# A change to a kernel

A Trainium2 kernel in Tile for eight cores. Each change is traced through the code before it is run; then its result is given, and at the end why.

## The inputs

From the reference program:

~~~python
kernel_name = 'mk_sandwich_d1_jaxref_r4_9d045a'
~~~

The reference program's inputs, by name, type and shape, before any split over the cores:

~~~text
L0_attn_x: bfloat16 [8, 1024, 256]
L0_attn_W_in: bfloat16 [1024, 256]
L0_attn_conv_w: bfloat16 [512, 1, 4]
L0_attn_conv_b: bfloat16 [512]
L0_attn_Wx: bfloat16 [96, 512]
L0_attn_Wdt: bfloat16 [512, 64]
L0_attn_b_dt: bfloat16 [512]
L0_attn_A_log: bfloat16 [512, 16]
L0_attn_Dp: bfloat16 [512]
L0_attn_conv_w_b: bfloat16 [512, 1, 4]
L0_attn_conv_b_b: bfloat16 [512]
L0_attn_Wx_b: bfloat16 [96, 512]
L0_attn_Wdt_b: bfloat16 [512, 64]
L0_attn_b_dt_b: bfloat16 [512]
L0_attn_A_log_b: bfloat16 [512, 16]
L0_attn_Dp_b: bfloat16 [512]
L0_attn_W_out: bfloat16 [256, 512]
L0_ffn_router_w: bfloat16 [256, 8]
L0_ffn_router_b: bfloat16 [8]
L0_ffn_sw1: bfloat16 [256, 512]
L0_ffn_sb1: bfloat16 [512]
L0_ffn_sw2: bfloat16 [512, 256]
L0_ffn_sb2: bfloat16 [256]
L0_ffn_rw1: bfloat16 [8, 256, 512]
L0_ffn_rb1: bfloat16 [8, 512]
L0_ffn_rw2: bfloat16 [8, 512, 256]
L0_ffn_rb2: bfloat16 [8, 256]
~~~

## The kernel

This version passes the check below.

~~~python
import concourse.tile as tile
import concourse.bass as bass
from concourse.bass import AP
from concourse import mybir
F32 = mybir.dt.float32
BF = mybir.dt.bfloat16
I32 = mybir.dt.int32
ACT = mybir.ActivationFunctionType
OP = mybir.AluOpType
ENG = mybir.EngineType
T, D, ED, EB, N, E, H = 1024, 256, 512, 4, 16, 8, 512
HF = 512
SEGS = [(0, 0, 512), (1, 512, 512), (0, 512, 256), (1, 256, 256), (0, 768, 256), (1, 0, 256)]
EPS = 1e-5
def input_shard_spec():
    return {"L0_attn_x": (("core_a", "core_b", "hbm"), None, None)}
def kernel(tc: tile.TileContext, ins: dict, outs: list) -> None:
    nc = tc.nc
    V, S, G, PE, SP = nc.vector, nc.scalar, nc.gpsimd, nc.tensor, nc.sync
    i = {k[3:]: v for k, v in ins.items()}
    out = outs[0]
    import contextlib
    ctx = contextlib.ExitStack()
    with ctx:
        cst = ctx.enter_context(tc.sbuf_pool(name="cst", bufs=1))
        wk = ctx.enter_context(tc.sbuf_pool(name="wk", bufs=2))
        dr = ctx.enter_context(tc.tile_pool(name="dr", bufs=1, space=bass.MemoryType.DRAM))
        ps = ctx.enter_context(tc.psum_pool(name="ps", bufs=1))
        ovp = ctx.enter_context(tc.sbuf_pool(name="ov", bufs=1))
        ov_at = [0]
        class Ov:
            def tile(self, shape, dt, name):
                n = 2 if dt == BF else 4
                for v in shape[1:]:
                    n *= v
                o = ov_at[0]
                ov_at[0] = o + (n + 31) // 32 * 32
                return ovp.tile(list(shape), dt, name=name, offset=o)
        ov = Ov()
        def mt(name="m", dt=F32, shape=(128, 512)):
            return ps.tile(list(shape), dt, name=name, tag="m", bufs=3)
        ident = cst.tile([128, 128], BF, name="ident")
        G.memset(ident[:], 1.0)
        G.affine_select(out=ident[:], in_=ident[:], compare_op=OP.is_equal, fill=0.0, base=0,
                        pattern=[[-1, 128]], channel_multiplier=1)
        xs = cst.tile([128, 8, 256], BF, name="xs")
        xr = i["attn_x"][0].rearrange("(a p) d -> p a d", p=128)
        SP.dma_start(out=xs[:, 0:4, :], in_=xr[:, 0:4, :])
        wi_raw = ov.tile([128, 8, 256], BF, name="wi_raw")
        wir = i["attn_W_in"].rearrange("(a p) d -> p a d", p=128)
        S.dma_start(out=wi_raw[:, 0:4, :], in_=wir[:, 0:4, :])
        SP.dma_start(out=xs[:, 4:8, :], in_=xr[:, 4:8, :])
        cw, cb, wx_raw, wdt_raw, bdt, alog, dp = [], [], [], [], [], [], []
        for d in range(2):
            sfx = "_b" if d else ""
            q = SP if d == 0 else S
            t = cst.tile([128, 4, 4], BF, name=f"cw{d}")
            q.dma_start(out=t[:], in_=i["attn_conv_w" + sfx].rearrange("(a p) o k -> p a (o k)", p=128))
            cw.append(t)
            t = cst.tile([128, 4], BF, name=f"cb{d}")
            q.dma_start(out=t[:], in_=i["attn_conv_b" + sfx].rearrange("(a p) -> p a", p=128))
            cb.append(t)
            t = ov.tile([96, 512], BF, name=f"wxr{d}")
            q.dma_start(out=t[:], in_=i["attn_Wx" + sfx][:, :])
            wx_raw.append(t)
            t = ov.tile([128, 4, 64], BF, name=f"wdtr{d}")
            q.dma_start(out=t[:], in_=i["attn_Wdt" + sfx].rearrange("(a p) r -> p a r", p=128))
            wdt_raw.append(t)
            t = cst.tile([128, 4], BF, name=f"bdt{d}")
            q.dma_start(out=t[:], in_=i["attn_b_dt" + sfx].rearrange("(a p) -> p a", p=128))
            bdt.append(t)
            t = cst.tile([128, 4, 16], BF, name=f"alog{d}")
            q.dma_start(out=t[:], in_=i["attn_A_log" + sfx].rearrange("(a p) n -> p a n", p=128))
            alog.append(t)
            t = cst.tile([128, 4], BF, name=f"dp{d}")
            q.dma_start(out=t[:], in_=i["attn_Dp" + sfx].rearrange("(a p) -> p a", p=128))
            dp.append(t)
        S.dma_start(out=wi_raw[:, 4:8, :], in_=wir[:, 4:8, :])
        wo_raw = ov.tile([128, 2, 512], BF, name="wo_raw")
        S.dma_start(out=wo_raw[:], in_=i["attn_W_out"].rearrange("(a p) e -> p a e", p=128))
        zz = cst.tile([128, 128], BF, name="zz")
        V.memset(zz[:], 0.0)
        zd = [dr.tile([128, 16, 128], BF, name=f"zd{k}") for k in range(4)]
        for k in range(4):
            SP.dma_start(out=zd[k][:], in_=zz[:].unsqueeze(1).to_broadcast([128, 16, 128]))
        cdr = [dr.tile([16, T], BF, name=f"cdr{d}") for d in range(2)]
        fw = {}
        rwt = cst.tile([128, 2, 8], BF, name="rwt")
        brow1 = cst.tile([128, 512], BF, name="brow1")
        brow2 = cst.tile([128, 256], BF, name="brow2")
        browr = cst.tile([128, 8], BF, name="browr")
        def load_ffn():
            w1 = fw["w1"] = ovp.tile([128, 9, 2, 512], BF, name="w1", offset=0)
            w2 = fw["w2"] = ovp.tile([128, 9, 4, 256], BF, name="w2", offset=9 * 2048)
            for t in (brow1, brow2, browr):
                V.memset(t[:], 0.0)
            for e in range(8):
                SP.dma_start(out=w1[:, e], in_=i["ffn_rw1"][e].rearrange("(k p) h -> p k h", p=128))
                SP.dma_start(out=w2[:, e], in_=i["ffn_rw2"][e].rearrange("(k p) h -> p k h", p=128))
            SP.dma_start(out=w1[:, 8], in_=i["ffn_sw1"].rearrange("(k p) h -> p k h", p=128))
            SP.dma_start(out=w2[:, 8], in_=i["ffn_sw2"].rearrange("(k p) h -> p k h", p=128))
            SP.dma_start(out=rwt[:], in_=i["ffn_router_w"].rearrange("(k p) h -> p k h", p=128))
            SP.dma_start(out=brow1[0:8, :], in_=i["ffn_rb1"][:, :])
            SP.dma_start(out=brow1[8:9, :], in_=i["ffn_sb1"][:].unsqueeze(0))
            SP.dma_start(out=brow2[0:8, :], in_=i["ffn_rb2"][:, :])
            SP.dma_start(out=brow2[8:9, :], in_=i["ffn_sb2"][:].unsqueeze(0))
            SP.dma_start(out=browr[0:1, :], in_=i["ffn_router_b"][:].unsqueeze(0))
        def rsqrt(var_ap, k, nm):
            ve = wk.tile([128, k], F32, name=f"ve_{nm}")
            y = wk.tile([128, k], F32, name=f"ry_{nm}")
            t = wk.tile([128, k], F32, name=f"rt_{nm}")
            V.tensor_scalar(ve[:], var_ap, EPS, None, OP.add)
            V.tensor_scalar(y[:].bitcast(I32), ve[:].bitcast(I32), -0.5, 1597463007.0, OP.mult, OP.add)
            for _ in range(3):
                V.scalar_tensor_tensor(t[:], y[:], -0.5, ve[:], OP.mult, OP.mult)
                V.tensor_tensor(t[:], t[:], y[:], OP.mult)
                V.scalar_tensor_tensor(y[:], t[:], 1.5, y[:], OP.add, OP.mult)
            return y
        def meanvar(aps, nm):
            k = len(aps)
            mv = wk.tile([128, k, 2], F32, name=f"mv_{nm}")
            for j, ap in enumerate(aps):
                st = wk.tile([128, 6], F32, name=f"st_{nm}")
                V.bn_stats(st[:], ap)
                V.bn_aggr(mv[:, j, :], st[:])
            return mv
        wiT = ov.tile([128, 2, 1024], BF, name="wiT")
        wxT = [ov.tile([128, 4, 96], BF, name=f"wxT{d}") for d in range(2)]
        wdtT = [ov.tile([64, 512], BF, name=f"wdtT{d}") for d in range(2)]
        woT = cst.tile([128, 4, 256], BF, name="woT")
        def tr_win(half):
            p = mt("ptr", BF, (128, 2, 4, 128))
            for m in range(4):
                for k in range(2):
                    PE.transpose(p[:, k, m, :], wi_raw[:, half * 4 + m, k * 128:(k + 1) * 128], ident[:])
            V.tensor_copy(wiT[:, :, half * 512:(half + 1) * 512], p[:].rearrange("p k m c -> p k (m c)"))
        def tr_wx(d):
            p = mt("ptr", BF, (128, 4, 96))
            for k in range(4):
                PE.transpose(p[:, k, :], wx_raw[d][:, k * 128:(k + 1) * 128], ident[0:96, 0:96])
            V.tensor_copy(wxT[d][:, :, 0:64], p[:, :, 0:64])
            V.tensor_copy(wxT[d][:, :, 64:80], p[:, :, 80:96])
            V.tensor_copy(wxT[d][:, :, 80:96], p[:, :, 64:80])
            p2 = mt("ptr", BF, (64, 4, 128))
            for k in range(4):
                PE.transpose(p2[:, k, :], wdt_raw[d][:, k, :], ident[:])
            V.tensor_copy(wdtT[d][:], p2[:].rearrange("p k c -> p (k c)"))
        def tr_wo():
            p = mt("ptr", BF, (128, 4, 2, 128))
            for a in range(2):
                for k in range(4):
                    PE.transpose(p[:, k, a, :], wo_raw[:, a, k * 128:(k + 1) * 128], ident[:])
            S.mul(woT[:], p[:].rearrange("p k a c -> p k (a c)"), 0.5)
        xnT = ov.tile([128, 2, T], BF, name="xnT")
        xfp = ov.tile([128, 4, T + 6], BF, name="xfp")
        sz = cst.tile([128, 4, T], BF, name="sz")
        V.memset(xfp[:, :, 0:3], 0.0)
        V.memset(xfp[:, :, T + 3:T + 6], 0.0)
        def ln1(half):
            mv = meanvar([xs[:, half * 4 + j, :] for j in range(4)], "h")
            rs = rsqrt(mv[:, :, 1], 4, "h")
            nm = wk.tile([128, 4], F32, name="nm_h")
            V.scalar_tensor_tensor(nm[:], mv[:, :, 0], -1.0, rs[:], OP.mult, OP.mult)
            p = mt("ptr", BF, (128, 2, 512))
            for j in range(4):
                xn = wk.tile([128, 256], BF, name="xn", bufs=3)
                V.tensor_scalar(xn[:], xs[:, half * 4 + j, :], rs[:, j:j + 1], nm[:, j:j + 1], OP.mult, OP.add)
                for k in range(2):
                    PE.transpose(p[:, k, j * 128:(j + 1) * 128], xn[:, k * 128:(k + 1) * 128], ident[:])
            S.copy(xnT[:, :, half * HF:(half + 1) * HF], p[:])
        def inproj(m, half):
            p = mt("pin")
            for k in range(2):
                PE.matmul(p[:], wiT[:, k, m * 128:(m + 1) * 128], xnT[:, k, half * HF:(half + 1) * HF],
                          start=(k == 0), stop=(k == 1))
            return p
        def inproj_x(half):
            for m in range(4):
                p = inproj(m, half)
                (V.tensor_copy if m % 2 else S.copy)(xfp[:, m, 3 + half * HF:3 + (half + 1) * HF], p[:])
        def inproj_z(half):
            for m in range(4):
                p = inproj(4 + m, half)
                S.activation(sz[:, m, half * HF:(half + 1) * HF], p[:], ACT.Silu)
        cd = [ov.tile([128, 4, 4, 128], BF, name=f"cd{d}") for d in range(2)]
        dd = cst.tile([128, 2, 4, 128], BF, name="dd")
        negA = [cst.tile([128, 4, 16], F32, name=f"negA{d}") for d in range(2)]
        def mk_diag(d):
            eng = V if d == 0 else G
            for b in range(4):
                for k in range(4):
                    eng.tensor_tensor(cd[d][:, b, k, :], ident[:], cw[d][:, b, k:k + 1].to_broadcast([128, 128]), OP.mult)
            for b in range(4):
                G.tensor_tensor(dd[:, d, b, :], ident[:], dp[d][:, b:b + 1].to_broadcast([128, 128]), OP.mult)
            S.activation(negA[d][:], alog[d][:], ACT.Exp)
            V.tensor_scalar(negA[d][:], negA[d][:], -1.0, None, OP.mult)
        xc = [cst.tile([128, 4, T], BF, name=f"xc{d}") for d in range(2)]
        dl = {}
        uT = {}
        bdg = {}
        def head(d, half):
            hs = slice(half * HF, (half + 1) * HF)
            for b in range(4):
                p = mt("pconv")
                for k in range(4):
                    o = half * HF + (k if d == 0 else 6 - k)
                    PE.matmul(p[:], cd[d][:, b, k, :], xfp[:, b, o:o + HF], start=(k == 0), stop=(k == 3))
                S.activation(xc[d][:, b, hs], p[:], ACT.Silu, bias=cb[d][:, b:b + 1])
                yield
            p = mt("pdbc", F32, (80, 512))
            for k in range(4):
                PE.matmul(p[:], wxT[d][:, k, 0:80], xc[d][:, k, hs], start=(k == 0), stop=(k == 3))
            pb = mt("pB", F32, (128, 4, 16))
            for tb in range(4):
                for k in range(4):
                    PE.matmul(pb[:, tb, :], xc[d][:, k, half * HF + tb * 128: half * HF + (tb + 1) * 128],
                              wxT[d][:, k, 80:96], start=(k == 0), stop=(k == 3))
            drT = wk.tile([80, 512], BF, name="drT")
            S.copy(drT[:], p[:])
            bt = wk.tile([128, 4, 16], BF, name="bt")
            V.tensor_copy(bt[:], pb[:])
            yield
            SP.dma_start(out=cdr[d][:, hs], in_=drT[64:80, :])
            for tb in range(4):
                z = zd[tb]
                ap = z[:]
                dg = AP(tensor=ap.tensor, offset=ap.offset, ap=[[16 * 128 + 1, 128], [128, 16], [1, 1]])
                SP.dma_start(out=dg, in_=bt[:, tb, :].unsqueeze(2))
                bd = wk.tile([128, 16, 128], BF, name="bdg", bufs=8)
                SP.dma_start(out=bd[:], in_=z[:])
                bdg[(d, half * 4 + tb)] = bd
            yield
            dlt = wk.tile([128, 4, HF], BF, name="dl", bufs=3)
            dl[(d, half)] = dlt
            for b in range(4):
                p = mt("pdt")
                PE.matmul(p[:], wdtT[d][:, b * 128:(b + 1) * 128], drT[0:64, :], start=True, stop=True)
                S.activation(dlt[:, b, :], p[:], ACT.Softplus, bias=bdt[d][:, b:b + 1])
                yield
            us = []
            for b in range(4):
                u = wk.tile([128, 512], BF, name="u", bufs=4)
                V.tensor_tensor(u[:], dlt[:, b, :], xc[d][:, b, hs], OP.mult)
                us.append(u)
            for tb in range(4):
                p = mt("puT", BF, (128, 512))
                for b in range(4):
                    PE.transpose(p[:, b * 128:(b + 1) * 128], us[b][:, tb * 128:(tb + 1) * 128], ident[:])
                ut = wk.tile([128, 512], BF, name="uT", bufs=12)
                uT[(d, half * 4 + tb)] = ut
                V.tensor_copy(ut[:], p[:])
                yield
        hc = [cst.tile([128, 4, 16], F32, name=f"hc{d}") for d in range(2)]
        groups = []
        for si, (d, t0, TC) in enumerate(SEGS):
            nper = 1024 // TC
            for b in range(4):
                for g in range(16 // nper):
                    groups.append((si, d, t0, TC, b, g, nper))
        NG = len(groups)
        st = [dict() for _ in range(NG)]
        yps = {}
        ygs = {}
        seen = [False, False]
        def dma_c(n):
            si, d, t0, TC, b, g, nper = groups[n]
            c = wk.tile([128, nper, TC], BF, name="crep", bufs=5)
            SP.dma_start(out=c[:], in_=cdr[d][g * nper:(g + 1) * nper, t0:t0 + TC].unsqueeze(0).to_broadcast([128, nper, TC]))
            st[n]["c"] = c
        def exps(n):
            si, d, t0, TC, b, g, nper = groups[n]
            a = wk.tile([128, nper, TC], BF, name="dA", bufs=6)
            for j in range(nper):
                k = g * nper + j
                S.activation(a[:, j, :], dl[(d, t0 // HF)][:, b, t0 % HF:t0 % HF + TC], ACT.Exp, scale=negA[d][:, b, k:k + 1])
            st[n]["a"] = a
        def bx(n):
            si, d, t0, TC, b, g, nper = groups[n]
            p = ps.tile([128, nper, TC], F32, name="bx", tag="bx", bufs=2)
            nb = max(1, 512 // TC)
            for q in range(nper // nb):
                for tb in range(TC // 128):
                    gt = t0 // 128 + tb
                    PE.matmul(p[:, q * nb:(q + 1) * nb, tb * 128:(tb + 1) * 128],
                              uT[(d, gt)][:, b * 128:(b + 1) * 128],
                              bdg[(d, gt)][:, g * nper + q * nb: g * nper + (q + 1) * nb, :],
                              start=True, stop=True)
            st[n]["bx"] = p
        def scan(n):
            si, d, t0, TC, b, g, nper = groups[n]
            a, p = st[n]["a"], st[n]["bx"]
            h = wk.tile([128, nper, TC], BF, name="h", bufs=4)
            first = si < 2
            for j in range(nper):
                k = g * nper + j
                sl = (slice(None), j, slice(None)) if d == 0 else (slice(None), j, slice(None, None, -1))
                ini = 0.0 if first else hc[d][:, b, k:k + 1]
                V.tensor_tensor_scan(h[sl], a[sl], p[sl], ini, OP.mult, OP.add)
            if si < 4:
                e = TC - 1 if d == 0 else 0
                V.tensor_copy(hc[d][:, b, g * nper:(g + 1) * nper], h[:, :, e])
            st[n]["h"] = h
        def cmul(n):
            si, d, t0, TC, b, g, nper = groups[n]
            gg = wk.tile([128, nper, TC], BF, name="G", bufs=4)
            G.tensor_tensor(gg[:], st[n]["h"][:], st[n]["c"][:], OP.mult)
            st[n]["g"] = gg
        def nsum(n):
            si, d, t0, TC, b, g, nper = groups[n]
            second = si >= 2
            if g == 0:
                yp = ps.tile([128, TC], F32, name="yp", tag="y", bufs=1)
                yps[(si, b)] = yp
                PE.matmul(yp[:], dd[:, d, b, :], xc[d][:, b, t0:t0 + TC], start=True, stop=False)
                if second:
                    PE.matmul(yp[:], ident[:], xc[1 - d][:, b, t0:t0 + TC], start=False, stop=False)
            yp = yps[(si, b)]
            last = (g + 1) * nper == 16
            for j in range(nper):
                PE.matmul(yp[:], ident[:], st[n]["g"][:, j, :], start=False, stop=(last and j == nper - 1))
            st[n].clear()
            if last:
                if not second:
                    S.copy(xc[d][:, b, t0:t0 + TC], yp[:])
                else:
                    if b == 0:
                        ygs[si] = wk.tile([128, 4, 256], BF, name="yg")
                    V.tensor_tensor(ygs[si][:, b, :], yp[:], sz[:, b, t0:t0 + TC], OP.mult)
        def ffn(si):
            d, t0, TC = SEGS[si]
            yg = ygs[si]
            pa = mt("pa", F32, (128, 2, 256))
            for tb in range(2):
                for k in range(4):
                    PE.matmul(pa[:, tb, :], yg[:, k, tb * 128:(tb + 1) * 128], woT[:, k, :], start=(k == 0), stop=(k == 3))
            yield
            mv = meanvar([pa[:, tb, :] for tb in range(2)], "a")
            rs = rsqrt(mv[:, :, 1], 2, "a")
            nm = wk.tile([128, 2], F32, name="nm_a")
            V.scalar_tensor_tensor(nm[:], mv[:, :, 0], -1.0, rs[:], OP.mult, OP.mult)
            yield
            x1 = wk.tile([128, 2, 256], F32, name="x1")
            for tb in range(2):
                V.scalar_tensor_tensor(x1[:, tb, :], pa[:, tb, :], rs[:, tb:tb + 1], xs[:, t0 // 128 + tb, :], OP.mult, OP.add)
            mv2 = meanvar([x1[:, tb, :] for tb in range(2)], "b")
            rs2 = rsqrt(mv2[:, :, 1], 2, "b")
            nm2 = wk.tile([128, 2], F32, name="nm_b")
            V.scalar_tensor_tensor(nm2[:], mv2[:, :, 0], -1.0, rs2[:], OP.mult, OP.mult)
            yield
            pt = mt("pt", BF, (128, 2, 256))
            xT = wk.tile([128, 2, 256], BF, name="xT")
            for tb in range(2):
                xn2 = wk.tile([128, 256], BF, name="xn2")
                S.activation(xn2[:], x1[:, tb, :], ACT.Identity, scale=rs2[:, tb:tb + 1], bias=nm2[:, tb:tb + 1])
                for k in range(2):
                    PE.transpose(pt[:, k, tb * 128:(tb + 1) * 128], xn2[:, k * 128:(k + 1) * 128], ident[:])
            S.copy(xT[:], pt[:])
            yield
            pr = mt("pr", F32, (128, 2, 8))
            for tb in range(2):
                for k in range(2):
                    PE.matmul(pr[:, tb, :], xT[:, k, tb * 128:(tb + 1) * 128], rwt[:, k, :], start=(k == 0), stop=False)
                PE.matmul(pr[:, tb, :], ident[:, 0:1].to_broadcast([128, 128]), browr[:], start=False, stop=True)
            lg = wk.tile([128, 2, 8], F32, name="lg")
            V.tensor_copy(lg[:], pr[:])
            top = wk.tile([128, 2, 8], F32, name="top")
            ex = wk.tile([128, 2, 8], F32, name="ex")
            sm = wk.tile([128, 2], F32, name="sm")
            nmx = wk.tile([128, 2], F32, name="nmx")
            w = wk.tile([128, 2, 8], F32, name="w")
            for tb in range(2):
                V.max(top[:, tb, :], lg[:, tb, :])
            V.tensor_scalar(nmx[:], top[:, :, 0], -1.0, None, OP.mult)
            for tb in range(2):
                S.activation(ex[:, tb, :], lg[:, tb, :], ACT.Exp, bias=nmx[:, tb:tb + 1], accum_out=sm[:, tb:tb + 1])
            yield
            V.reciprocal(sm[:], sm[:])
            for tb in range(2):
                V.scalar_tensor_tensor(w[:, tb, :], lg[:, tb, :], top[:, tb, 1:2], ex[:, tb, :], OP.is_ge, OP.mult)
                V.tensor_scalar(w[:, tb, :], w[:, tb, :], sm[:, tb:tb + 1], None, OP.mult)
            yield
            acc = wk.tile([128, 2, 256], F32, name="acc")
            order = [8] + list(range(8))
            hh = {}
            def up(e):
                h1 = wk.tile([128, 4, 256], BF, name="h1", bufs=2)
                for hp in range(2):
                    p = mt("pu", F32, (128, 2, 256))
                    for q in range(2):
                        hb = hp * 2 + q
                        for k in range(2):
                            PE.matmul(p[:, q, :], fw["w1"][:, e, k, hb * 128:(hb + 1) * 128], xT[:, k, :], start=(k == 0), stop=False)
                        PE.matmul(p[:, q, :], brow1[:, hb * 128:(hb + 1) * 128], ident[:, e:e + 1].to_broadcast([128, 256]), start=False, stop=True)
                    S.activation(h1[:, hp * 2:hp * 2 + 2, :], p[:], ACT.Gelu)
                hh[e] = h1
            def down(e):
                h1 = hh.pop(e)
                p = mt("po", F32, (128, 2, 256))
                for tb in range(2):
                    for hb in range(4):
                        PE.matmul(p[:, tb, :], h1[:, hb, tb * 128:(tb + 1) * 128], fw["w2"][:, e, hb, :], start=(hb == 0), stop=False)
                    PE.matmul(p[:, tb, :], ident[:, e:e + 1].to_broadcast([128, 128]), brow2[:], start=False, stop=True)
                if e == 8:
                    S.copy(acc[:], p[:])
                else:
                    for tb in range(2):
                        V.scalar_tensor_tensor(acc[:, tb, :], p[:, tb, :], w[:, tb, e:e + 1], acc[:, tb, :], OP.mult, OP.add)
            for n, e in enumerate(order):
                up(e)
                if n >= 1:
                    down(order[n - 1])
                yield
            down(order[-1])
            mv3 = meanvar([acc[:, tb, :] for tb in range(2)], "c")
            rs3 = rsqrt(mv3[:, :, 1], 2, "c")
            nm3 = wk.tile([128, 2], F32, name="nm_c")
            V.scalar_tensor_tensor(nm3[:], mv3[:, :, 0], -1.0, rs3[:], OP.mult, OP.mult)
            V.tensor_tensor(nm3[:], nm3[:], nm[:], OP.add)
            mine = wk.tile([128, 2, 256], BF, name="mine")
            for tb in range(2):
                o1 = wk.tile([128, 256], F32, name="o1")
                V.scalar_tensor_tensor(o1[:], acc[:, tb, :], rs3[:, tb:tb + 1], x1[:, tb, :], OP.mult, OP.add)
                S.activation(mine[:, tb, :], o1[:], ACT.Identity, bias=nm3[:, tb:tb + 1])
            yield
            every = wk.tile([128, 8, 512], BF, name="every", bufs=1)
            with tc.collective(replica_groups=[list(range(8))], shared_outs=[every[:]], sems=1) as cc:
                (recv,) = cc.sems
                inc = cc.remote_dma_broadcast_einops(every[:], mine[:].rearrange("p a d -> p (a d)"), remote_sem=recv, repeat="R p f -> S p R f")
                cc.wait_inc(recv, inc, acquire=[every[:]])
            for tb in range(2):
                SP.dma_start(out=out[:, t0 + tb * 128:t0 + (tb + 1) * 128, :].rearrange("r p d -> p r d"),
                             in_=every[:].rearrange("p r (a d) -> p r a d", a=2)[:, :, tb, :])
            yield
        def drain(g):
            for _ in g:
                pass
        tr_win(0)
        ln1(0)
        mk_diag(0)
        inproj_x(0)
        tr_wx(0)
        ln1(1)
        inproj_x(1)
        drain(head(0, 0))
        tr_win(1)
        mk_diag(1)
        tr_wx(1)
        def rest():
            yield from head(1, 1)
            inproj_z(0)
            yield
            inproj_z(1)
            yield
            tr_wo()
            yield
        def rest2():
            yield from head(0, 1)
            yield from head(1, 0)
            load_ffn()
            yield
        import collections
        bg = collections.deque()
        bg.append((rest(), 26))
        LAG_C, LAG_A, LAG_B = 4, 3, 1
        LAG_S = 3
        credit = 0.0
        for n in range(-LAG_C, NG + LAG_S):
            if 0 <= n < NG:
                si, d, t0, TC, b, g, nper = groups[n]
                if b == 0 and g == 0:
                    if si == 1:
                        bg.append((rest2(), 26))
            if bg:
                it, steps = bg[0]
                for _ in range(1):
                    try:
                        next(it)
                    except StopIteration:
                        bg.popleft()
                        break
            k = n + LAG_C
            if 0 <= k < NG:
                dma_c(k)
            k = n + LAG_A
            if 0 <= k < NG:
                exps(k)
            k = n + LAG_B
            if 0 <= k < NG:
                bx(k)
            if 0 <= n < NG:
                scan(n)
                cmul(n)
            k = n - LAG_S
            if 0 <= k < NG:
                nsum(k)
                si, d, t0, TC, b, g, nper = groups[k]
                if si >= 2 and b == 3 and (g + 1) * nper == 16:
                    bg.append((ffn(si), 16))
        while bg:
            drain(bg.popleft()[0])
~~~

## The check

Each version is built for the chip and then run in the instruction-level simulator with its race detector on. The run must end, and the outputs must be finite and agree with the reference within bounds. A version can fail by a data race, a semaphore race, a deadlock, NaN or inf, wrong values, a read of memory that it has not written, or a refusal by the build. The simulator fills memory that was never written with NaN and refuses most reads of bytes that still belong to an earlier tile. Tile gives a tile its slot at its first write; tiles of one tag take their slots in the order in which the code first writes them, while other ready work may be reordered; a deadlock over slots is found when the kernel is built. The race detector takes semaphore waits and drains, with what follows from them, as order. Queue order serves between TensorE's matmuls and transposes, except in the row-tile case below; on another engine it does not order a compute instruction's write after an earlier compute instruction's read, whatever the distance. It also counts as data races, when nothing orders them, two engines on one PSUM bank and 32-partition quadrant, reads included; two matmuls from different row tiles of one tiling mode into one bank and quadrant; and two Pool instructions in which different Q7 cores both read or both write the same 16 partitions, the cores being counted from each operand's start partition. A wait on an engine's compute instruction covers its earlier compute instructions. Most reads of SBUF or PSUM bytes last written under another tensor's name are refused, padding included.

## Change 1, to the kernel above

~~~diff
--- before.py
+++ after.py
@@ -105,17 +105,16 @@
             SP.dma_start(out=brow2[0:8, :], in_=i["ffn_rb2"][:, :])
             SP.dma_start(out=brow2[8:9, :], in_=i["ffn_sb2"][:].unsqueeze(0))
             SP.dma_start(out=browr[0:1, :], in_=i["ffn_router_b"][:].unsqueeze(0))
+        epsc = cst.tile([128, 1], F32, name="epsc")
+        V.memset(epsc[:], EPS)
         def rsqrt(var_ap, k, nm):
-            ve = wk.tile([128, k], F32, name=f"ve_{nm}")
+            t = wk.tile([128, k], F32, name=f"rt_{nm}")
             y = wk.tile([128, k], F32, name=f"ry_{nm}")
-            t = wk.tile([128, k], F32, name=f"rt_{nm}")
-            V.tensor_scalar(ve[:], var_ap, EPS, None, OP.add)
-            V.tensor_scalar(y[:].bitcast(I32), ve[:].bitcast(I32), -0.5, 1597463007.0, OP.mult, OP.add)
-            for _ in range(3):
-                V.scalar_tensor_tensor(t[:], y[:], -0.5, ve[:], OP.mult, OP.mult)
-                V.tensor_tensor(t[:], t[:], y[:], OP.mult)
-                V.scalar_tensor_tensor(y[:], t[:], 1.5, y[:], OP.add, OP.mult)
+            S.activation(t[:], var_ap, ACT.Ln, bias=epsc[:])
+            S.activation(y[:], t[:], ACT.Exp, scale=-0.5)
             return y
+        def main_tables():
+            S.preload_act_table_set("natural_log_exp_and_others")
         def meanvar(aps, nm):
             k = len(aps)
             mv = wk.tile([128, k, 2], F32, name=f"mv_{nm}")
@@ -206,7 +205,9 @@
                     o = half * HF + (k if d == 0 else 6 - k)
                     PE.matmul(p[:], cd[d][:, b, k, :], xfp[:, b, o:o + HF], start=(k == 0), stop=(k == 3))
                 S.activation(xc[d][:, b, hs], p[:], ACT.Silu, bias=cb[d][:, b:b + 1])
-                yield
+                if b == 3:
+                    main_tables()
+                yield b < 3
             p = mt("pdbc", F32, (80, 512))
             for k in range(4):
                 PE.matmul(p[:], wxT[d][:, k, 0:80], xc[d][:, k, hs], start=(k == 0), stop=(k == 3))
@@ -215,42 +216,49 @@
                 for k in range(4):
                     PE.matmul(pb[:, tb, :], xc[d][:, k, half * HF + tb * 128: half * HF + (tb + 1) * 128],
                               wxT[d][:, k, 80:96], start=(k == 0), stop=(k == 3))
+            yield False
             drT = wk.tile([80, 512], BF, name="drT")
             S.copy(drT[:], p[:])
             bt = wk.tile([128, 4, 16], BF, name="bt")
             V.tensor_copy(bt[:], pb[:])
-            yield
             SP.dma_start(out=cdr[d][:, hs], in_=drT[64:80, :])
             for tb in range(4):
                 z = zd[tb]
                 ap = z[:]
                 dg = AP(tensor=ap.tensor, offset=ap.offset, ap=[[16 * 128 + 1, 128], [128, 16], [1, 1]])
                 SP.dma_start(out=dg, in_=bt[:, tb, :].unsqueeze(2))
-                bd = wk.tile([128, 16, 128], BF, name="bdg", bufs=8)
-                SP.dma_start(out=bd[:], in_=z[:])
-                bdg[(d, half * 4 + tb)] = bd
-            yield
+            yield False
             dlt = wk.tile([128, 4, HF], BF, name="dl", bufs=3)
             dl[(d, half)] = dlt
             for b in range(4):
                 p = mt("pdt")
                 PE.matmul(p[:], wdtT[d][:, b * 128:(b + 1) * 128], drT[0:64, :], start=True, stop=True)
                 S.activation(dlt[:, b, :], p[:], ACT.Softplus, bias=bdt[d][:, b:b + 1])
-                yield
+                if b == 3:
+                    main_tables()
+                if b == 1:
+                    yield True
+            yield False
+            for tb in range(4):
+                bd = wk.tile([128, 16, 128], BF, name="bdg", bufs=8)
+                SP.dma_start(out=bd[:], in_=zd[tb][:])
+                bdg[(d, half * 4 + tb)] = bd
             us = []
             for b in range(4):
                 u = wk.tile([128, 512], BF, name="u", bufs=4)
                 V.tensor_tensor(u[:], dlt[:, b, :], xc[d][:, b, hs], OP.mult)
                 us.append(u)
+            yield False
             for tb in range(4):
                 p = mt("puT", BF, (128, 512))
                 for b in range(4):
                     PE.transpose(p[:, b * 128:(b + 1) * 128], us[b][:, tb * 128:(tb + 1) * 128], ident[:])
                 ut = wk.tile([128, 512], BF, name="uT", bufs=12)
                 uT[(d, half * 4 + tb)] = ut
-                V.tensor_copy(ut[:], p[:])
-                yield
-        hc = [cst.tile([128, 4, 16], F32, name=f"hc{d}") for d in range(2)]
+                S.copy(ut[:], p[:])
+                if tb % 2:
+                    yield False
+        hc = [cst.tile([128, 4, 16], BF, name=f"hc{d}") for d in range(2)]
         groups = []
         for si, (d, t0, TC) in enumerate(SEGS):
             nper = 1024 // TC
@@ -269,36 +277,54 @@
             st[n]["c"] = c
         def exps(n):
             si, d, t0, TC, b, g, nper = groups[n]
-            a = wk.tile([128, nper, TC], BF, name="dA", bufs=6)
+            a = wk.tile([128, nper, TC], BF, name="dA", bufs=8)
             for j in range(nper):
                 k = g * nper + j
                 S.activation(a[:, j, :], dl[(d, t0 // HF)][:, b, t0 % HF:t0 % HF + TC], ACT.Exp, scale=negA[d][:, b, k:k + 1])
             st[n]["a"] = a
+        def carry(n):
+            si, d, t0, TC, b, g, nper = groups[n]
+            if si < 2:
+                return
+            a = st[n]["a"]
+            f = 0 if d == 0 else TC - 1
+            t = wk.tile([128, nper], BF, name="cy", bufs=4)
+            G.tensor_tensor(t[:], a[:, :, f], hc[d][:, b, g * nper:(g + 1) * nper], OP.mult)
+            G.memset(a[:, :, f:f + 1], 0.0)
+            st[n]["cy"] = t
         def bx(n):
             si, d, t0, TC, b, g, nper = groups[n]
             p = ps.tile([128, nper, TC], F32, name="bx", tag="bx", bufs=2)
             nb = max(1, 512 // TC)
+            f = 0 if d == 0 else TC - 1
             for q in range(nper // nb):
                 for tb in range(TC // 128):
                     gt = t0 // 128 + tb
+                    cy = si >= 2 and f // 128 == tb
                     PE.matmul(p[:, q * nb:(q + 1) * nb, tb * 128:(tb + 1) * 128],
                               uT[(d, gt)][:, b * 128:(b + 1) * 128],
                               bdg[(d, gt)][:, g * nper + q * nb: g * nper + (q + 1) * nb, :],
-                              start=True, stop=True)
+                              start=True, stop=not cy)
+                    if cy:
+                        PE.matmul(p[:, q * nb:(q + 1) * nb, f], ident[:], st[n]["cy"][:, q * nb:(q + 1) * nb],
+                                  start=False, stop=True)
             st[n]["bx"] = p
         def scan(n):
             si, d, t0, TC, b, g, nper = groups[n]
             a, p = st[n]["a"], st[n]["bx"]
             h = wk.tile([128, nper, TC], BF, name="h", bufs=4)
-            first = si < 2
-            for j in range(nper):
-                k = g * nper + j
-                sl = (slice(None), j, slice(None)) if d == 0 else (slice(None), j, slice(None, None, -1))
-                ini = 0.0 if first else hc[d][:, b, k:k + 1]
-                V.tensor_tensor_scan(h[sl], a[sl], p[sl], ini, OP.mult, OP.add)
+            if si < 2:
+                for j in range(nper):
+                    sl = (slice(None), j, slice(None)) if d == 0 else (slice(None), j, slice(None, None, -1))
+                    V.tensor_tensor_scan(h[sl], a[sl], p[sl], 0.0, OP.mult, OP.add)
+            else:
+                fl = [x[:].rearrange("p a b -> p (a b)") for x in (h, a, p)]
+                if d == 1:
+                    fl = [x[:, ::-1] for x in fl]
+                V.tensor_tensor_scan(fl[0], fl[1], fl[2], 0.0, OP.mult, OP.add)
             if si < 4:
                 e = TC - 1 if d == 0 else 0
-                V.tensor_copy(hc[d][:, b, g * nper:(g + 1) * nper], h[:, :, e])
+                SP.dma_start(out=hc[d][:, b, g * nper:(g + 1) * nper].unsqueeze(2), in_=h[:, :, e:e + 1])
             st[n]["h"] = h
         def cmul(n):
             si, d, t0, TC, b, g, nper = groups[n]
@@ -333,20 +359,20 @@
             for tb in range(2):
                 for k in range(4):
                     PE.matmul(pa[:, tb, :], yg[:, k, tb * 128:(tb + 1) * 128], woT[:, k, :], start=(k == 0), stop=(k == 3))
-            yield
+            yield False
             mv = meanvar([pa[:, tb, :] for tb in range(2)], "a")
             rs = rsqrt(mv[:, :, 1], 2, "a")
+            yield False
             nm = wk.tile([128, 2], F32, name="nm_a")
             V.scalar_tensor_tensor(nm[:], mv[:, :, 0], -1.0, rs[:], OP.mult, OP.mult)
-            yield
             x1 = wk.tile([128, 2, 256], F32, name="x1")
             for tb in range(2):
                 V.scalar_tensor_tensor(x1[:, tb, :], pa[:, tb, :], rs[:, tb:tb + 1], xs[:, t0 // 128 + tb, :], OP.mult, OP.add)
             mv2 = meanvar([x1[:, tb, :] for tb in range(2)], "b")
             rs2 = rsqrt(mv2[:, :, 1], 2, "b")
+            yield False
             nm2 = wk.tile([128, 2], F32, name="nm_b")
             V.scalar_tensor_tensor(nm2[:], mv2[:, :, 0], -1.0, rs2[:], OP.mult, OP.mult)
-            yield
             pt = mt("pt", BF, (128, 2, 256))
             xT = wk.tile([128, 2, 256], BF, name="xT")
             for tb in range(2):
@@ -354,13 +380,14 @@
                 S.activation(xn2[:], x1[:, tb, :], ACT.Identity, scale=rs2[:, tb:tb + 1], bias=nm2[:, tb:tb + 1])
                 for k in range(2):
                     PE.transpose(pt[:, k, tb * 128:(tb + 1) * 128], xn2[:, k * 128:(k + 1) * 128], ident[:])
+            yield False
             S.copy(xT[:], pt[:])
-            yield
             pr = mt("pr", F32, (128, 2, 8))
             for tb in range(2):
                 for k in range(2):
                     PE.matmul(pr[:, tb, :], xT[:, k, tb * 128:(tb + 1) * 128], rwt[:, k, :], start=(k == 0), stop=False)
                 PE.matmul(pr[:, tb, :], ident[:, 0:1].to_broadcast([128, 128]), browr[:], start=False, stop=True)
+            yield False
             lg = wk.tile([128, 2, 8], F32, name="lg")
             V.tensor_copy(lg[:], pr[:])
             top = wk.tile([128, 2, 8], F32, name="top")
@@ -373,17 +400,16 @@
             V.tensor_scalar(nmx[:], top[:, :, 0], -1.0, None, OP.mult)
             for tb in range(2):
                 S.activation(ex[:, tb, :], lg[:, tb, :], ACT.Exp, bias=nmx[:, tb:tb + 1], accum_out=sm[:, tb:tb + 1])
-            yield
+            yield False
             V.reciprocal(sm[:], sm[:])
             for tb in range(2):
                 V.scalar_tensor_tensor(w[:, tb, :], lg[:, tb, :], top[:, tb, 1:2], ex[:, tb, :], OP.is_ge, OP.mult)
-                V.tensor_scalar(w[:, tb, :], w[:, tb, :], sm[:, tb:tb + 1], None, OP.mult)
-            yield
+            V.tensor_tensor(w[:], w[:], sm[:].unsqueeze(2).to_broadcast([128, 2, 8]), OP.mult)
             acc = wk.tile([128, 2, 256], F32, name="acc")
             order = [8] + list(range(8))
             hh = {}
             def up(e):
-                h1 = wk.tile([128, 4, 256], BF, name="h1", bufs=2)
+                h1 = wk.tile([128, 4, 256], BF, name="h1", bufs=4)
                 for hp in range(2):
                     p = mt("pu", F32, (128, 2, 256))
                     for q in range(2):
@@ -405,14 +431,23 @@
                 else:
                     for tb in range(2):
                         V.scalar_tensor_tensor(acc[:, tb, :], p[:, tb, :], w[:, tb, e:e + 1], acc[:, tb, :], OP.mult, OP.add)
-            for n, e in enumerate(order):
-                up(e)
-                if n >= 1:
-                    down(order[n - 1])
-                yield
-            down(order[-1])
+            pend = []
+            for b3 in range(3):
+                for j in range(3):
+                    e = order[b3 * 3 + j]
+                    up(e)
+                    if j == 2:
+                        main_tables()
+                    if pend:
+                        down(pend.pop(0))
+                    yield j < 2
+                pend += order[b3 * 3:b3 * 3 + 3]
+            while pend:
+                down(pend.pop(0))
+                yield False
             mv3 = meanvar([acc[:, tb, :] for tb in range(2)], "c")
             rs3 = rsqrt(mv3[:, :, 1], 2, "c")
+            yield False
             nm3 = wk.tile([128, 2], F32, name="nm_c")
             V.scalar_tensor_tensor(nm3[:], mv3[:, :, 0], -1.0, rs3[:], OP.mult, OP.mult)
             V.tensor_tensor(nm3[:], nm3[:], nm[:], OP.add)
@@ -421,73 +456,90 @@
                 o1 = wk.tile([128, 256], F32, name="o1")
                 V.scalar_tensor_tensor(o1[:], acc[:, tb, :], rs3[:, tb:tb + 1], x1[:, tb, :], OP.mult, OP.add)
                 S.activation(mine[:, tb, :], o1[:], ACT.Identity, bias=nm3[:, tb:tb + 1])
-            yield
-            every = wk.tile([128, 8, 512], BF, name="every", bufs=1)
-            with tc.collective(replica_groups=[list(range(8))], shared_outs=[every[:]], sems=1) as cc:
-                (recv,) = cc.sems
-                inc = cc.remote_dma_broadcast_einops(every[:], mine[:].rearrange("p a d -> p (a d)"), remote_sem=recv, repeat="R p f -> S p R f")
-                cc.wait_inc(recv, inc, acquire=[every[:]])
+            q = si - 2
+            inc = cc.remote_dma_broadcast_einops(every[q][:], mine[:].rearrange("p a d -> p (a d)"), remote_sem=cc.sems[q], repeat="R p f -> S p R f")
+            cc.wait_inc(cc.sems[q], inc, acquire=[every[q][:]])
+            for _ in range(4):
+                yield False
             for tb in range(2):
                 SP.dma_start(out=out[:, t0 + tb * 128:t0 + (tb + 1) * 128, :].rearrange("r p d -> p r d"),
-                             in_=every[:].rearrange("p r (a d) -> p r a d", a=2)[:, :, tb, :])
-            yield
+                             in_=every[q][:].rearrange("p r (a d) -> p r a d", a=2)[:, :, tb, :])
+            yield False
         def drain(g):
             for _ in g:
                 pass
+        every = [dr.tile([128, 8, 512], BF, name=f"every{q}") for q in range(4)]
+        main_tables()
+        cc = ctx.enter_context(tc.collective(replica_groups=[list(range(8))], shared_outs=[t[:] for t in every], sems=4))
+        ctx.enter_context(tc.manual_schedule())
         tr_win(0)
         ln1(0)
         mk_diag(0)
         inproj_x(0)
         tr_wx(0)
-        ln1(1)
-        inproj_x(1)
         drain(head(0, 0))
-        tr_win(1)
-        mk_diag(1)
-        tr_wx(1)
         def rest():
+            ln1(1)
+            mk_diag(1)
+            yield False
+            inproj_x(1)
+            yield False
+            tr_win(1)
+            tr_wx(1)
+            yield False
             yield from head(1, 1)
-            inproj_z(0)
-            yield
-            inproj_z(1)
-            yield
+            for q in range(2):
+                for m in range(4):
+                    p = inproj(4 + m, q)
+                    S.activation(sz[:, m, q * HF:(q + 1) * HF], p[:], ACT.Silu)
+                    if q == 1 and m == 3:
+                        main_tables()
+                    if m % 2:
+                        yield not (q == 1 and m == 3)
             tr_wo()
-            yield
+            yield False
         def rest2():
             yield from head(0, 1)
             yield from head(1, 0)
             load_ffn()
-            yield
+            yield False
         import collections
-        bg = collections.deque()
-        bg.append((rest(), 26))
-        LAG_C, LAG_A, LAG_B = 4, 3, 1
-        LAG_S = 3
+        bg = collections.deque([rest()])
+        LAG_C, LA, LAG_S = 4, 5, 3
+        cur = [0]
+        hold = [False]
+        def emit_exps(upto, most):
+            while cur[0] <= min(upto, NG - 1) and most > 0:
+                exps(cur[0])
+                cur[0] += 1
+                most -= 1
+        def bg_step():
+            while bg:
+                try:
+                    hold[0] = next(bg[0])
+                    return True
+                except StopIteration:
+                    bg.popleft()
+            hold[0] = False
+            return False
+        for k in range(LAG_C):
+            dma_c(k)
+        emit_exps(1, 2)
+        bx(0)
         credit = 0.0
-        for n in range(-LAG_C, NG + LAG_S):
-            if 0 <= n < NG:
+        for n in range(0, NG + LAG_S):
+            if n < NG:
                 si, d, t0, TC, b, g, nper = groups[n]
-                if b == 0 and g == 0:
-                    if si == 1:
-                        bg.append((rest2(), 26))
-            if bg:
-                it, steps = bg[0]
-                for _ in range(1):
-                    try:
-                        next(it)
-                    except StopIteration:
-                        bg.popleft()
-                        break
-            k = n + LAG_C
-            if 0 <= k < NG:
-                dma_c(k)
-            k = n + LAG_A
-            if 0 <= k < NG:
-                exps(k)
-            k = n + LAG_B
-            if 0 <= k < NG:
-                bx(k)
-            if 0 <= n < NG:
+                if b == 0 and g == 0 and si == 1:
+                    bg.append(rest2())
+                if n + LAG_C < NG:
+                    dma_c(n + LAG_C)
+                emit_exps(n + 2, 3)
+                if not hold[0]:
+                    emit_exps(n + LA, 2)
+                if n + 1 < NG:
+                    carry(n + 1)
+                    bx(n + 1)
                 scan(n)
                 cmul(n)
             k = n - LAG_S
@@ -495,6 +547,10 @@
                 nsum(k)
                 si, d, t0, TC, b, g, nper = groups[k]
                 if si >= 2 and b == 3 and (g + 1) * nper == 16:
-                    bg.append((ffn(si), 16))
-        while bg:
-            drain(bg.popleft()[0])
+                    bg.append(ffn(si))
+            credit += 1.35 if n > 64 else 1.0
+            while credit >= 1.0:
+                credit -= 1.0
+                bg_step()
+        while bg_step():
+            pass
~~~

### Trace

1. Hunks in order.
 - `rsqrt` becomes ACT `Ln` with bias `epsc`, then `Exp`; tag `ve_*` goes. `main_tables` preloads a table set.
 - `head`: yields move. The `bdg` loads (`bufs=8`) go after the `dl` writes; `uT` is evacuated by ACT.
 - `hc` becomes BF16.
 - `exps`: `dA` goes to 8 buffers. `carry` is new on Pool, with tag `cy`. `bx` gains a matmul for the carry.
 - `scan`: one flat scan for `si >= 2`; `hc` is filled by an SP DMA.
 - `ffn`: `h1` goes to 4 buffers, `up` and `down` run in batches of three, and `every` becomes four DRAM tiles under one collective with four semaphores.
 - Driver: `tc.manual_schedule()` is entered, `rest`/`rest2` are re-cut, and the main loop uses `credit` and `hold`.

2. `rsqrt`. `epsc` is written by `V.memset(epsc[:], EPS)` before `ln1(0)`. `exp(-0.5*ln(var+eps))` is the inverse root, and both inputs are positive. The Trainium skill's ScalarE page puts exp and ln in `natural_log_exp_and_others`, and says the loads for other functions are normally inserted by the compiler. Closed.

3. `carry` and the flat scan. Does zeroing `a` lose the state? For d=0, f=0: `t = a[:,:,0]*hc`, then `a[:,:,0]=0`, so the scan restarts at each row from `bx[0]+t`. For d=1, the reversed 1024-element view meets f=TC-1=255 first in each row. Both are right. The read of `a` and the memset of it are on Pool with start partition 0 in both; the dependency is on one tile, which Tile tracks. Closed.

4. `bx` bits. TC=256, nper=4, nb=2: each q fills one bank. For d=0 the order is tb=0 with `start=True`, the carry matmul with `start=False` on columns 0 and 256 of the bank, then tb=1 with `start=True`. The Trainium skill's PSUM page says a first matmul clears bits over the bank but not data. The carry follows its own main matmul, so the bits it needs are set. For d=1, tb=1 starts and the carry lands on columns 255 and 511 right after. The values are kept.

5. `hc`. Group 64 (segment 2) reads `hc[0][:,0,0:4]`, written by DMAs at n=0 and n=1 in 2-column pieces. Group 96 reads what groups 64 to 79 wrote. Every column is written under the name `hc` before its read. Closed.

6. Space. Large `wk` tags: `bdg` 32768, `dl` 12288, `uT` 12288, `crep` 10240, `dA` 16384, `h` 8192, `G` 8192, `h1` 8192, `u`, `yg`, `x1`, `acc` 4096 each, `xT`, `drT`, `o1`, `mine` 2048 each, `xn` 1536, `xn2` 1024, `bt` 256: 135936 bytes. `cst` is about 36 KB and `ov` about 37440. The sum is near 210000 of about 212,800. Against the passing code: `every` −8192, `dA` +4096, `h1` +4096, `cy` +128, `epsc` +32, `hc` −256, `ve_*` −256. The total does not rise.

7. PSUM and `h1`. 3 `m` + 2×2 `bx` + 1 `y` = 8 banks. In `ffn`, `pa` is held over two yields, and only one generator runs at a time. `h1`: three are live after the first batch; the fourth `up` makes four, and `down` frees one before the fifth. Closed.

8. Availability of head data. `rest` takes 3 + 11 steps through `head(1, 1)`, so `dl[(1,1)]` exists before `emit_exps(n + LA, 2)` reaches group 32 at n=27. `rest2` is appended at n=32. `head(0,1)` runs at n=32 to 42 and `head(1,0)` at n=43 to 53, before group 64 and group 80 need them. No key is missing. `load_ffn` follows at n=54, after the last reads of the `ov` tiles.

9. Slots under the fixed order. `dl` has 3: (1,0) takes the slot of (0,0), whose last exps, group 31, are emitted by about n=26. `uT` has 12: (1,0) takes those of (0,0), read last by `bx(31)` at n=30. Both fit.

10. `bdg` has 8 slots: (0,0) and (1,1) fill them. (0,1), at n=40, takes those of (0,0), free after n=30. (1,0) takes those of (1,1). When is that? `head(1,0)` steps: convolutions n=43 to 46, `pdbc` 47, copies 48, `dl` 49 and 50, `bdg` loads at n=51. Who still reads (1,1)? Segment 1 is groups 32 to 63, and each `bx` loops over gt=4..7, so all four tiles are read until `bx(63)`, emitted at n=62. At n=51 only `bx(52)` has been emitted.

11. Does anything let the write wait without harm? `SP.dma_start(out=bd[:], in_=zd[tb][:])` cannot take a slot until `bx(63)`. Behind it on SP stand `dma_c(56)` and later. `cmul(56)` needs that `crep`; `h` has 4 slots freed by `cmul`, and `bx` has 2 slots freed by `scan`. So `scan(60)` waits for `cmul(56)`, `bx(62)` waits for `scan(60)`, and `bx(63)` lies beyond. If the code order is the issue order, the circle closes. Before the change, other ready work could pass the blocked load; `ctx.enter_context(tc.manual_schedule())` appears to withdraw that freedom. Its body is not printed.

12. Collective. Each `every[q]` has its own semaphore `cc.sems[q]`, awaited with `acquire` before the output DMA. No semaphore is shared by two segments.

13. Weighing: arithmetic, space and semaphores hold. The `bdg` circle at n=51 is independent of timing if manual scheduling keeps the written order on SP, as its name says. If it lets ready work overtake, the version would pass. The forecast is a deadlock over the `bdg` slots, found at build.

Verdict before the run: it deadlocks (chance of passing: 42 in 100).

### Result

The version deadlocked.

~~~text
concourse.bass_interp.DeadlockException: Deadlock detected!
Tile bdg_2038 (needed by I-2039, InstDMACopy from kernel.py::244) is waiting for a slot of tag 'bdg' (without tag= or offset=, a tile's tag is its name) of pool 'wk' (bufs=8); all of that tag's slots are held by bdg_1676, bdg_1678, bdg_1680, bdg_1682, bdg_872, bdg_874, bdg_876, bdg_878.
Tile h_2213 (needed by I-2214, InstTensorScalarPtr from kernel.py::319) is waiting for a slot of tag 'h' (without tag= or offset=, a tile's tag is its name) of pool 'wk' (bufs=4); all of that tag's slots are held by h_2068, h_2104, h_2140, h_2191.
Tile bx_2226 (needed by I-2227, InstMatmult from kernel.py::304) is waiting for a slot of tag 'bx' (without tag= or offset=, a tile's tag is its name) of pool 'ps' (bufs=2); all of that tag's slots are held by bx_2182, bx_2204.
If the tiles on a line above must be live at the same time, raise bufs= for their tag or give some of them another tag.
Core 0, ins I-2041, InstDMACopy from kernel.py::244 deadlocked waiting for instruction I-2039, InstDMACopy from kernel.py::244 to start in instruction I-2041
Core 0, ins I-2043, InstDMACopy from kernel.py::244 deadlocked waiting for instruction I-2041, InstDMACopy from kernel.py::244 to start in instruction I-2043
Core 0, ins I-2055, InstDMACopy from kernel.py::276 deadlocked waiting for instruction I-2045, InstDMACopy from kernel.py::244 to start in instruction I-2055
Core 0, ins I-2071, InstDMACopy from kernel.py::327 deadlocked waiting for instruction I-2055, InstDMACopy from kernel.py::276 to start in instruction I-2071
Core 0, ins I-2091, InstDMACopy from kernel.py::276 deadlocked waiting for instruction I-2055, InstDMACopy from kernel.py::276 to start in instruction I-2091
Core 0, ins I-2091, InstDMACopy from kernel.py::276 deadlocked waiting for instruction I-2071, InstDMACopy from kernel.py::327 to start in instruction I-2091
[cut]
~~~

## Trying a fix

Steps 10 and 11 found it: bdg_2038 is the first (1,0) load; bdg_872 to bdg_878 are the (1,1) tiles, read until bx(63); h_2213 and bx_2226 close the circle. Those loads must be issued after bx(63), at n=62, and before bx(80), at n=79.

~~~diff
--- before.py
+++ after.py
@@ -198,4 +198,9 @@
         uT = {}
         bdg = {}
+        def load_bd(d, half):
+            for tb in range(4):
+                bd = wk.tile([128, 16, 128], BF, name="bdg", bufs=8)
+                SP.dma_start(out=bd[:], in_=zd[tb][:])
+                bdg[(d, half * 4 + tb)] = bd
         def head(d, half):
             hs = slice(half * HF, (half + 1) * HF)
@@ -240,8 +245,6 @@
                     yield True
             yield False
-            for tb in range(4):
-                bd = wk.tile([128, 16, 128], BF, name="bdg", bufs=8)
-                SP.dma_start(out=bd[:], in_=zd[tb][:])
-                bdg[(d, half * 4 + tb)] = bd
+            if (d, half) != (1, 0):
+                load_bd(d, half)
             us = []
             for b in range(4):
@@ -533,4 +536,6 @@
                 if b == 0 and g == 0 and si == 1:
                     bg.append(rest2())
+                if b == 0 and g == 0 and si == 2:
+                    load_bd(1, 0)
                 if n + LAG_C < NG:
                     dma_c(n + LAG_C)
~~~

At n=64 every reader of the (1,1) tiles is already issued, and bx(80) comes at n=79. No later head overwrites zd, so its diagonals keep. Slot counts and space are unchanged. The other tags, yg included, appear to be reused only after their last reader is written. The remaining risk is a fault hidden so far, in the collective on DRAM tiles or the flat scan. Chance of passing: 77 in 100.

The patched version passed the check.

The pass confirms that late (1,0) loads break the circle, on the simulator but not on a chip. The patch cures the fault; it gives up issuing those loads 13 trips earlier, at n=51. "must be issued after bx(63)" is too strict: issued at the end of n=57, they would leave `scan(61)`, the last scan that `bx(63)` waits for, free to run. Adding `bdg` slots was not tried.

## Why change 1 failed

The rule comes from the message and the code: a load that waits for a slot must not stand at its queue's head before work that the slot's last reader needs. The passing kernel also wrote this load at n=51, but Tile could move ready work past it. `ctx.enter_context(tc.manual_schedule())` likely withdraws that freedom; its body is not printed, but the waits "to start" on SP fit it.

On a chip. The build stops while the instructions are being ordered, so no program exists and nothing reaches a chip.

The trace in hindsight. Steps 10 and 11 decided it: step 10 by its count of trips, step 11 by looking at what stands behind the stuck load on SP.

Step 11 is false where it says "`h` has 4 slots freed by `cmul`": below segment 4 the `hc` DMA reads `h` too, and from `scan(52)` on that DMA is itself behind the stuck loads. So "`scan(60)` waits for `cmul(56)`" should be `scan(56)` waiting for an `h` slot, all four being held for the `hc` copies of groups 52 to 55. Then "`bx(62)` waits for `scan(60)`" should be `bx(58)` waiting for `scan(56)`.

The doubt over the unprinted `manual_schedule` is settled for this load: it was not overtaken. The patched version passed, so no second fault that the check can see lay behind the first. Step 5 is loose where it says that group 96 reads what groups 64 to 79 wrote: group 96 reads only what group 64 wrote, and the rest of segment 4 reads the rest, which does not change the outcome.

To carry over. When a change fixes the written issue order, check for every instruction whose first write takes a used pool slot, loads included, whether the last reader of the old tile, and all that this reader needs, can run without anything written behind that instruction on its queue. List what stands there, including small copies that hold other tiles.
